# A change to a kernel

A Trainium2 kernel in raw Bass. Each change is traced through the code before it is run; then its result is given, and at the end why.

## The inputs

From the reference program:

~~~python
kernel_name = 'mk_metaformer_d1_conv_nhwc1024_r4_d81d26'
~~~

The reference program's inputs, by name, type and shape:

~~~text
x: float32 [1, 64, 32, 256]
L0_conv_pairs: float32 [1, 32, 32, 32]
L0_conv_ln_m_g: float32 [64]
L0_conv_ln_m_b: float32 [64]
L0_conv_ln_p_g: float32 [32]
L0_conv_ln_p_b: float32 [32]
L0_conv_Wq: float32 [64, 64]
L0_conv_Wk: float32 [64, 64]
L0_conv_Wv: float32 [64, 64]
L0_conv_Wg: float32 [64, 64]
L0_conv_bg: float32 [64]
L0_conv_Wb: float32 [32, 8]
L0_conv_Wo: float32 [64, 64]
L0_conv_bo: float32 [64]
L0_ffn_router_w: float32 [256, 8]
L0_ffn_router_b: float32 [8]
L0_ffn_gate_w: float32 [8, 256, 512]
L0_ffn_gate_b: float32 [8, 512]
L0_ffn_up_w: float32 [8, 256, 512]
L0_ffn_up_b: float32 [8, 512]
L0_ffn_down_w: float32 [8, 512, 256]
L0_ffn_down_b: float32 [8, 256]
~~~

## The kernel

This version passes the check below. Parts that the changes do not touch are left out, as marked.

~~~python
import concourse.bass as bass
from concourse import mybir
from contextlib import ExitStack
D_MODEL = 64
N_SEQ = 32
L_COL = 256
HEADS = 8
D_HEAD = D_MODEL // HEADS
P_DIM = 32
EXPERTS = 8
FF = 512
P = 128
N_HALF = N_SEQ // 2
QUADS = N_HALF // 4
L_HALF = L_COL // 2
GROUP = 4
CHUNK = 16
PAIR = 2 * CHUNK
PAIRS = L_COL // PAIR
TOK = CHUNK * N_SEQ
VCOL = D_HEAD + 1
Q_SCALE = float(D_HEAD) ** -0.5
TOKENS = D_MODEL * N_SEQ
TILES = TOKENS // P
TOP_K = 2
SLOTS = P
BLOCKS = (TOKENS * TOP_K + EXPERTS * (SLOTS - 1)) // SLOTS
BODY = (BLOCKS - 3) // 4
W_EXP = 2 * 2 * FF + (FF // P) * L_COL
# ... lines 30 to 32 left out
PIECE = ASSIGN // PIECES
EPS_COL = 1e-6
EPS_TOK = 1e-5
def build(nc, x, pairs, ln_m_g, ln_m_b, ln_p_g, ln_p_b, Wq, Wk, Wv, Wg, bg, Wb, Wo, bo,
          router_w, router_b, gate_w, gate_b, up_w, up_b, down_w, down_b, out):
    fp32, fp16, i32 = mybir.dt.float32, mybir.dt.float16, mybir.dt.int32
    ALU, ACT, AX = mybir.AluOpType, mybir.ActivationFunctionType, mybir.AxisListType
    ctx = ExitStack()
    with ctx:
        def sb(name, shape, dt=fp32):
            return ctx.enter_context(nc.sbuf_tensor(name, shape, dt))
        def sem(name):
            return ctx.enter_context(nc.semaphore(name))
        x_rows = sb("x_rows", [P, N_HALF, L_COL])
        z_stack = sb("z_stack", [P, L_COL, N_SEQ], fp16)
        w_exp = sb("w_exp", [P, EXPERTS * 2 * W_EXP], fp16)
        w_stage = sb("w_stage", [P, 3, W_PIECE])
        kq = sb("kq", [P, GROUP * TOK + 2 * TOK])
# ... lines 51 to 55 left out
        g_pre = sb("g_pre", [P, 2 * 4 * D_MODEL])
        att_n = sb("att_n", [P, 4, 2, D_MODEL])
# ... lines 58 to 62 left out
        ident_h = sb("ident_h", [P, P], fp16)
        ones_h = sb("ones_h", [P, P], fp16)
        w_hi = sb("w_hi", [P, 4 * D_MODEL], fp16)
        w_lo = sb("w_lo", [P, 4 * D_MODEL], fp16)
        bias_t = sb("bias_t", [64, 2 * P], fp16)
        pick = sb("pick", [64, P], fp16)
# ... lines 69 to 74 stand in the diff
        wo_half2 = sb("wo_half2", [P, 2, D_MODEL])
        center = gate[:, 1, 0:P]
# ... lines 77 to 84 stand in the diff
        q_sb = [kq[:, GROUP * TOK + TOK * i:GROUP * TOK + TOK * (i + 1)] for i in range(2)]
# ... lines 86 to 108 stand in the diff
        neg_mean = g_pre[:, 96:112]
# ... lines 110 to 119 stand in the diff
        minus_mean = gate[:, 1, P:2 * P]
        wo_half = g_pre[:, 128:192]
        z_flat = z_stack[:].rearrange("p l n -> p (l n)")
        z_stack_v = z_stack[:].rearrange("p (a l) (h n) -> p a l h n", a=2, h=2)
        xn = z_stack[:].rearrange("p l n -> p (l n)").bitcast(fp32).rearrange("p (n l) -> p n l", n=N_HALF)
# ... lines 125 to 184 left out
        def steps(eng, signal):
            count = [0]
            def step(ins):
                ins.then_inc(signal, 1)
                count[0] += 1
                eng.wait_ge(signal, count[0])
                return count[0]
# ... lines 192 to 200 stand in the diff
            rden_ready norm_ready gate_ready gate_one gated_ready x1_ready w_hi_done w_hi_pool w_lo_done
# ... lines 202 to 211 left out
        def _(sp):
# ... lines 213 to 225 left out
            def load_weights(e):
                parts = (gate_w[e].rearrange("(c p) i -> p c i", p=P), up_w[e].rearrange("(c p) i -> p c i", p=P),
                         down_w[e].rearrange("(c p) l -> p c l", p=P))
                for k in range(3):
                    if e >= 1:
                        if k < 2:
                            sp.wait_ge(s["w_hi_done"], 2 * (e - 1) + k + 1)
                        sp.wait_ge(s["w_lo_done"], 3 * (e - 1) + k + 1)
                    c = 2 if k < 2 else 4
# ... lines 235 to 248 stand in the diff
                if j >= 1 and j + 3 < PAIRS:
                    copy_tokens(j + 3)
                load_weights(j + 1)
            o_view = out[0:TOKENS, :].rearrange("(d h n) l -> h d n l", h=2, n=N_HALF)
            for part in range(2):
                sp.wait_ge(s["x1_ready"], 1 + PAIRS // 2 * (part + 1))
                cols = slice(L_HALF * part, L_HALF * (part + 1))
# ... lines 256 to 287 left out
        def _(pool):
            const = steps(pool, s["const_p"])
# ... lines 290 to 294 left out
            eye(ident_h[:])
            for h in range(2):
                rows = pick[32 * h:32 * h + 32, :].rearrange("p (u n) -> p u n", u=4)
                const(pool.memset(rows, 0.0))
                const(pool.affine_select(out=rows, in_=rows, compare_op=ALU.not_equal, fill=1.0, base=0,
# ... lines 300 to 311 stand in the diff
            for b in range(2):
                ones(pool.memset(v_t[:, b, :], 0.0))
# ... lines 314 to 324 stand in the diff
            def split_weights():
                prep(pool.tensor_tensor(w_lo[0:64, :], w_fold[0:64, :], w_hi[0:64, :], ALU.subtract))
# ... lines 327 to 344 stand in the diff
            def weights_low(e, pieces):
                for k in pieces:
                    pool.wait_ge(s["w_hi_done"], 2 * e + k + 1)
                    hi = w_exp[:, bass.ds(e * 2 * W_EXP + k * W_PIECE, W_PIECE)]
                    lo = w_exp[:, bass.ds(e * 2 * W_EXP + W_EXP + k * W_PIECE, W_PIECE)]
                    pool.tensor_tensor(lo, w_stage[:, k, :], hi, ALU.subtract).then_inc(s["w_lo_done"], 1)
# ... lines 351 to 440 left out
        def _(pe):
# ... lines 442 to 445 left out
            def fold_vectors():
                pe.wait_ge(s["par_in"], 16 * N_PAR)
# ... lines 448 to 452 left out
                for c in range(2):
# ... lines 454 to 521 stand in the diff
                pe.wait_ge(s["q_ready"], j + 1)
                for t in range(8):
                    for w, st in ((w_hi, True), (w_lo, False)):
                        mm = pe.matmul(bank[4][:, D_MODEL * t:D_MODEL * t + D_MODEL],
                                       z[:, P * t:P * t + P], w[:, 128:192], start=st, stop=not st)
                mm.then_inc(s["v_ps"], 1)
            def gates(j, z):
                pe.wait_ge(s["k_ready"], GROUP * (j + 1))
                for w, st in ((w_hi, True), (w_lo, False)):
                    for c in range(2):
                        mm = pe.matmul(bank[5][64 * c:64 * c + 64, :], w[:, 192:256],
# ... lines 533 to 535 left out
            def scores(j, par, first=False):
                pe.wait_ge(s["k_ready"], GROUP * (j + 1))
                if not first:
                    pe.wait_ge(s["sub_ready"], 2 * j)
                for c in range(2):
                    for g in range(2):
                        pe.matmul(bank[2 * c + g], pick[:],
                                  bias_t[:, P * g:P * g + P].unsqueeze(1).broadcast_to([64, 4, P]),
                                  start=True, stop=False, skip_group_check=True)
                for q in range(4):
                    for u in range(4):
                        i = 4 * q + u
                        for c in range(2):
                            for g in range(2):
                                r0 = 64 * c + 32 * g
                                mm = pe.matmul(bank[2 * c + g][32 * u:32 * u + 32, P * q:P * q + P],
                                               q_sb[par][r0:r0 + 32, 32 * i:32 * i + 32],
                                               k_exp[r0:r0 + 32, :, 32 * i:32 * i + 32],
                                               start=False, stop=True, skip_group_check=True)
                mm.then_inc(s["s_ps"], 1)
# ... lines 556 to 575 left out
            def project_out(j):
                pe.wait_ge(s["gated_ready"], j + 1)
                turned = att_t[:].rearrange("p (u q h n) -> p h q u n", u=4, q=4, h=2)
                for c in range(2):
                    for h in range(2):
                        mm = pe.matmul(bank[7][64 * h:64 * h + 64, 256 * c:256 * c + 256], wo_half2[:, c, :],
                                       turned[:, h], start=True, stop=True)
                mm.then_inc(s["wo_ps"], 1)
            def pe_step(j, par, first=False):
# ... lines 585 to 593 left out
                attend(j, 0, par, first=first)
# ... lines 595 to 606 stand in the diff
                pe_step(2 * i + 2, 0)
            def router_tokens(c, k):
                if c == 1:
                    pe.wait_ge(s["rt_sb"], k + 1)
                for t in range(4):
                    mm = pe.transpose(bank[k][:, P * t:P * t + P], x_rows[:, 4 * k + t, P * c:P * c + P], ident[:])
                mm.then_inc(s["rt_ps"], 1)
            def router_logits(c, k):
                pe.wait_ge(s["rt_sb"], 4 * c + k + 1)
                mm = pe.matmul(bank[4][32 * k:32 * k + 32, :], rw_pad[:, c, :], x_t[c][k], start=(c == 0),
# ... lines 617 to 666 left out
            GU = [[bank[0], bank[1]], [bank[2], bank[3]]]
            XT, HT, YB = bank[4], bank[5], bank[6]
# ... lines 669 to 743 left out
            pe_block(2 * BODY, 1, more=1)
# ... lines 745 to 793 stand in the diff
                    act.wait_ge(s["ones_ready"], N_ONES)
                if j >= 2:
                    act.wait_ge(s["av_ps"], 2 * (j - 1))
                for u in range(GROUP):
                    rows = slice(32 * u, 32 * u + 32)
                    act.activation(v_tile[j % 2][rows, :, :, u, 0:D_HEAD],
                                   bank[4][rows, :].rearrange("p (t h c) -> p t h c", t=8, h=HEADS),
                                   ACT.Copy).then_inc(s["v_ready"], 1)
            def gate_tanh(j):
# ... lines 803 to 805 left out
                act.activation(gate[:, j % 2, :], bank[5], ACT.Tanh, bias=gb_col, scale=0.5)\
                    .then_inc(s["gate_ready"], 1)
            def queries_out(j):
# ... lines 809 to 822 stand in the diff
                act.activation(s_exp[:, c, :, :], s_exp[:, c, :, :], ACT.Exp).then_inc(s["exp_ready"], 1)
            def weights_high(e, k):
                act.wait_ge(s[f"w_in{k}"], 16 * (e + 1))
                act.activation(w_exp[:, bass.ds(e * 2 * W_EXP + k * W_PIECE, W_PIECE)], w_stage[:, k, :],
                               ACT.Copy).then_inc(s["w_hi_done"], 1)
            def act_step(j):
# ... lines 829 to 836 left out
                if more:
# ... lines 838 to 845 stand in the diff
                act_step(j)
            def tokens_out(c, k):
                act.wait_ge(s["rt_ps"], 4 * c + k + 1)
                act.activation(x_t[c][k], bank[k][:], ACT.Copy).then_inc(s["rt_sb"], 1)
# ... lines 850 to 852 left out
            tokens_out(0, 3)
# ... lines 854 to 865 stand in the diff
            for n in range(TILES - 4):
# ... lines 867 to 873 stand in the diff
                    act.wait_ge(s["gu_ps"], 2 * (b - 1))
                act.activation(x_hi[par], bank[4][:, 0:L_COL].rearrange("p (c t) -> p c t", c=2),
                               ACT.Copy).then_inc(s["xh_ready"], 1)
# ... lines 877 to 907 left out
        def _(dve):
            step = steps(dve, s["dve_step"])
            n_v = [0]
# ... lines 911 to 923 stand in the diff
                    step(last)
# ... lines 925 to 934 stand in the diff
            step(dve.tensor_scalar(small_i[:, 1:2], small_i[:, 0:1], 3, 3, ALU.logical_shift_right, ALU.bitwise_and))
# ... lines 936 to 944 stand in the diff
                dve.wait_ge(s["stats_ready"], done + len(rows))
                for n in rows:
                    dve.bn_aggr(mv[:, n, :], bn[:, n, :]).then_inc(s["mean_ready"], 1)
            for q in range(QUADS):
# ... lines 949 to 1018 stand in the diff
                                  AX.X, ALU.max).then_inc(s["max_ready"], 1)
            def soften(j, c):
# ... lines 1021 to 1023 left out
                rows = "p g (a m) -> p (g a) m"
# ... lines 1025 to 1057 left out
            def dve_step(j):
# ... lines 1059 to 1068 left out
                soften(j, 1)
# ... lines 1070 to 1076 stand in the diff
            normalise(PAIRS - 1, 0)
# ... lines 1078 to 1080 left out
            dve.tensor_copy(rw_pad[:, :, 0:EXPERTS], rw_sb).then_inc(s["rw_ready"], 1)
# ... lines 1082 to 1086 left out
            for n in range(TILES // 2, TILES):
                dve.bn_stats(bn2[:, n, 0:6], x_rows[:, n, head]).then_inc(s["stats_ready"], 1)
            add_rows(PAIRS - 1)
            dve.wait_ge(s["x1_ready"], 1 + PAIRS)
            for n in range(TILES):
                dve.bn_stats(bn2[:, n, 6:12], x_rows[:, n, tail]).then_inc(s["stats_ready"], 1)
            dve.wait_ge(s["stats_ready"], 3 * TILES)
# ... lines 1094 to 1107 stand in the diff
            step(dve.tensor_scalar(spare_row, spare_row, float(TOKENS + 1), None, ALU.add))
            dve.wait_ge(s["lt_ps"], 1)
            all_experts = [P, TILES, EXPERTS]
            rev_b = rev_f.unsqueeze(1).broadcast_to(all_experts)
# ... lines 1112 to 1262 left out
~~~

## The check

Each version is built for the chip and then run in the instruction-level simulator with its race detector on. The run must end, and the outputs must be finite and agree with the reference within bounds. A version can fail by a data race, a semaphore race, a deadlock, NaN or inf, wrong values, a read of memory that it has not written, or a refusal by the build. The simulator fills memory that was never written with NaN and refuses most reads of bytes that still belong to an earlier tile.

## Change 1, to the kernel above

~~~diff
--- before.py
+++ after.py
@@ -69,6 +69,8 @@
         head_mask = sb("head_mask", [P, GROUP])
         kb_head = sb("kb_head", [P, GROUP])
         small = sb("small", [P, 218])
+        tok_s = sb("tok_s", [P, 2, 4, 32])
+        pair_c = sb("pair_c", [P, 64])
         small_i = sb("small_i", [P, 2], i32)
         maxes = sb("maxes", [P, 2, 2 * CHUNK])
         rden = sb("rden", [P, 2, 32])
@@ -77,8 +79,9 @@
         before = k_lo[:, 384:512]
         banks = ctx.enter_context(nc.psum_tensor("bank", [P, 8, 512], fp32))
         bank = [banks[:, i, :] for i in range(8)]
-        centred = [(bank[i], bank[i + 1]) for i in (0, 2, 6, 0)]
-        stacked = [(bank[i], bank[i + 1]) for i in (4, 4, 4, 6)]
+        order = (0, 2, 1, 3)
+        stages = [(h, q) for h in range(2) for q in order]
+        stacked = [bank[k] for k in range(QUADS)] + [bank[6 + k % 2] for k in range(QUADS)]
         et_flat = e_t[:].rearrange("p a b c -> p (a b c)")
         se_flat = s_exp[:].rearrange("p a b c -> p (a b c)")
         k_exp = kq[:, 0:GROUP * TOK].rearrange("p (h t) -> p h t", h=GROUP)
@@ -86,23 +89,28 @@
         z_pair = [z_two[:, i, :] for i in range(2)]
         qe_words = kq[:, 0:GROUP * TOK]
         ve_flat = v_flat[:, 0:3072]
-        spare = [w_exp[:, 2 * W_EXP * e:2 * W_EXP * (e + 1)].bitcast(fp32) for e in (EXPERTS - 2, EXPERTS - 1)]
-        z_words = spare[1][:, 0:2048]
-        par_flat = spare[1][:, 2048:]
+        spare = [w_exp[:, 2 * W_EXP * e:2 * W_EXP * (e + 1)].bitcast(fp32) for e in (EXPERTS - 3, EXPERTS - 2, EXPERTS - 1)]
+        z_words = spare[2][:, 0:2048]
+        par_flat = spare[2][:, 2048:]
         x_col = [t[:, 1024 * i:1024 * (i + 1)].rearrange("p (n l) -> p n l", n=4)
                  for t, i in ((et_flat, 0), (et_flat, 1), (z_words, 1))]
         x_col = [[t[:, n, :] for n in range(4)] for t in x_col]
         x_col.append([t[:, L_COL * n:L_COL * (n + 1)] for t in (gate[:, 0, :], att_t) for n in range(2)])
-        squares = [se_flat[:, 512 * h:512 * (h + 1)] for h in range(2)]
-        z_tok = [se_flat[:, 1024 + 512 * h:1024 + 512 * (h + 1)] for h in range(2)]
-        z_parts = [z_words.bitcast(fp16)[:, 1024 * h:1024 * (h + 1)].rearrange("p (t s d) -> p t s d", t=8, s=2) for h in range(2)]
+        squares = [se_flat[:, TOK * k:TOK * (k + 1)] for k in range(QUADS)]
+        z_tok = [kq[:, TOK * k:TOK * (k + 1)] for k in range(QUADS)]\
+            + [et_flat[:, TOK * k:TOK * (k + 1)] for k in range(QUADS)]
+        z_parts = [spare[0][:, TOK * k:TOK * (k + 1)] for k in range(6)]\
+            + [z_words[:, TOK * k:TOK * (k + 1)] for k in range(2)]
+        z_parts = [z.bitcast(fp16).rearrange("p (t s d) -> p t s d", t=8, s=2) for z in z_parts]
         w_raw = par_flat[:, 0:256]
         w_fold = par_flat[:, 256:512]
-        pair_g = par_flat[0:32, 512:544]
-        pair_b = par_flat[0:32, 544:576]
-        wb_sb = par_flat[0:32, 768:776]
-        pr = [spare[0][0:32, 1024 * i:1024 * (i + 1)].rearrange("p (i c) -> p i c", c=P_DIM) for i in range(3)]
-        pair_s = att_n[0:32].rearrange("p u c v -> p (u c v)")
+        pr = [spare[1][:, 256 * i:256 * (i + 1)].rearrange("p (i c) -> p i c", c=P_DIM) for i in range(2)]
+        pair_g, pair_b = pair_c[:, 0:1], pair_c[:, 1:2]
+        wb_sb = pair_c[:, 2:10]
+        pair_mv = pair_c[:, 16:32].rearrange("p (j s) -> p j s", s=2)
+        pair_sd, pair_r, pair_t = (pair_c[:, 32 + 8 * i:40 + 8 * i] for i in range(3))
+        eps_col, eps_tok = pair_c[:, 12:13], pair_c[:, 13:14]
+        bn_pair = g_pre[:, 320:368].rearrange("p (j s) -> p j s", s=6)
         bn = g_pre[:, 0:96].rearrange("p (n s) -> p n s", s=6)
         bn2 = g_pre[:, 128:320].rearrange("p (n s) -> p n s", s=12)
         mv = small[:, 0:32].rearrange("p (n s) -> p n s", s=2)
@@ -110,10 +118,10 @@
         g_col, b_col, bo_col, bg_col, qb_col, kb_col, vb_col, gb_col = (small[:, 144 + i:145 + i] for i in range(8))
         v_tile = [v_t[:, i, :].rearrange("p (t h b c) -> p t h b c", t=8, h=HEADS, b=GROUP) for i in range(2)]
         N_TABLES = 11
-        N_CONST, N_PAR, N_CENTER, N_ONES, N_PREP = 10, 18, 5, 2 + 2 * 4, 1 + 1 + 1 + 1 + 2
+        N_CONST, N_PAR, N_CENTER, N_ONES, N_PREP = 10, 18, 7, 2 + 2 * 4, 1 + 1 + 1 + 1 + 2
         var_col, sd_col, rs_col, tmp_col = (small[:, 32 + 16 * i:48 + 16 * i] for i in range(4))
-        sum_tok, var_tok, sd_tok = (small[:, 96 + 16 * i:112 + 16 * i] for i in range(3))
-        rs_tok, tmp_tok = (small[:, 160 + 16 * i:176 + 16 * i] for i in range(2))
+        sd_tok = small[:, 96:112]
+        sum_tok, sd_all, rs_tok, tmp_tok = ([tok_s[:, h, i, :] for h in range(2)] for i in range(4))
         rw_sb = small[:, 192:208].rearrange("p (c e) -> p c e", c=2)
         rb_row = small[:, 208:216]
         spare_row = small[:, 216:217]
@@ -192,9 +200,9 @@
             return step
         names = """
             const_p const_v z_in0 z_in1 dve_step x_in0 x_in1 x_in2 x_in3 par_in pairs_in pair_par_in r_in
-            w_in0 w_in1 w_in2 w_prep ones_ready pair_v pool_pair root_in root_out table_loaded
-            stats_ready mean_ready negm_ready xcol_dve xcol_act cen_ready sq_ready
-            ztok_ready zhi_ready zlo_ready zlo_last ztr_ready zst0 zst1 zst_last
+            w_in0 w_in1 w_in2 w_prep ones_ready pair_v pool_pair root_out table_loaded
+            stats_ready mean_ready negm_ready xcol_dve xcol_act cen_ready sq_ready sum_ready pair_stats
+            ztok_ready zhi_ready zlo_pool zlo_dve ztr_ready zst_act zst_dve
             pe_prep pe_bias vec_copied bias_copied
             q_ps k_ps v_ps g_ps s_ps av_ps at_ps wo_ps
             q_ready k_ready max_ready sub_ready exp_ready et_ready v_ready
@@ -235,14 +243,15 @@
                     sp.dma_start(w_stage[:, k, :].rearrange("p (c i) -> p c i", c=c),
                                  parts[k]).then_inc(s[f"w_in{k}"], 16)
             def copy_tokens(j):
+                if j == 4:
+                    sp.wait_ge(s["zst_dve"], 1 + QUADS)
                 if j >= 4:
                     sp.wait_ge(s["g_ps"], j - 1)
                 sp.dma_start(z_pair[j % 2], z_flat[:, PAIR * N_SEQ * j:PAIR * N_SEQ * (j + 1)])\
                     .then_inc(s[f"z_in{j % 2}"], 16)
             load_weights(0)
-            sp.wait_ge(s["zst_last"], 1)
-            sp.wait_ge(s["zst0"], QUADS)
-            sp.wait_ge(s["zst1"], QUADS - 1)
+            sp.wait_ge(s["zst_act"], QUADS - 1)
+            sp.wait_ge(s["zst_dve"], 1)
             copy_tokens(2)
             copy_tokens(3)
             for j in range(PAIRS - 1):
@@ -300,12 +309,11 @@
                                          pattern=[[0, 4], [-1, N_SEQ]], channel_multiplier=1))
             const(pool.memset(wo_half2[:], 0.0))
             const(pool.iota(small_i[:, 0:1], pattern=[[0, 1]], base=0, channel_multiplier=1))
-            mean_b = pair_s[:, 0:32].unsqueeze(2).broadcast_to([32, N_SEQ, P_DIM])
-            rstd_b = pair_s[:, 64:96].unsqueeze(2).broadcast_to([32, N_SEQ, P_DIM])
+            mean_b = pair_mv[:, :, 0:1].broadcast_to([P, 8, P_DIM])
+            rstd_b = pair_r.unsqueeze(2).broadcast_to([P, 8, P_DIM])
             pair = steps(pool, s["pool_pair"])
-            pool.wait_ge(s["pair_v"], 1)
+            pool.wait_ge(s["pair_stats"], 16)
             pair(pool.tensor_tensor(pr[0], pr[0], mean_b, ALU.subtract))
-            pair(pool.tensor_tensor(pr[1], pr[0], pr[0], ALU.mult))
             prep = steps(pool, s["w_prep"])
             prep(pool.memset(w_lo[64:128, :], 0.0))
             ones = steps(pool, s["ones_ready"])
@@ -314,11 +322,8 @@
             for t in v_tile:
                 for u in range(4):
                     ones(pool.memset(t[32 * u:32 * u + 32, :, :, u, D_HEAD], 1.0))
-            pool.wait_ge(s["pair_par_in"], 48)
-            pool.wait_ge(s["pair_v"], 2)
+            pool.wait_ge(s["pair_v"], 1)
             pair(pool.tensor_tensor(pr[0], pr[0], rstd_b, ALU.mult))
-            pair(pool.tensor_tensor(pr[0], pr[0], pair_g.unsqueeze(1).broadcast_to([32, N_SEQ, P_DIM]), ALU.mult))
-            pair(pool.tensor_tensor(pr[0], pr[0], pair_b.unsqueeze(1).broadcast_to([32, N_SEQ, P_DIM]), ALU.add))
             def prepare_weights():
                 pool.wait_ge(s["par_in"], 16 * N_PAR)
                 prep(pool.tensor_scalar(w_fold, w_raw, g_col, None, ALU.mult))
@@ -327,18 +332,13 @@
                 for b in range(2):
                     rows = slice(64 * b, 64 * b + 64)
                     prep(pool.tensor_scalar(wo_half2[rows, b, :], wo_half[rows, :], 0.5, None, ALU.mult))
-            for q in range(QUADS):
-                for h in range(2 if q < QUADS - 1 else 1):
-                    t = 2 * q + h
-                    pool.wait_ge(s["zhi_ready"], t + 1)
-                    pool.tensor_tensor(z_parts[h][:, :, 1, :], z_tok[h].rearrange("p (t d) -> p t d", t=8),
-                                       z_parts[h][:, :, 0, :], ALU.subtract).then_inc(s["zlo_ready"], 1)
-                if q == 0:
-                    prepare_weights()
-                if q == 1:
-                    prep(pool.tensor_copy(w_hi[:], w_fold))
-                if q == 2:
-                    split_weights()
+            prepare_weights()
+            prep(pool.tensor_copy(w_hi[:], w_fold))
+            split_weights()
+            for k in range(0, 2 * QUADS, 2):
+                pool.wait_ge(s["zhi_ready"], k + 1)
+                pool.tensor_tensor(z_parts[k][:, :, 1, :], z_tok[k].rearrange("p (t d) -> p t d", t=8),
+                                   z_parts[k][:, :, 0, :], ALU.subtract).then_inc(s["zlo_pool"], 1)
             def gate_plus_one(j):
                 pool.wait_ge(s["gate_ready"], j + 1)
                 pool.tensor_scalar(gate[:, j % 2, :], gate[:, j % 2, :], 1.0, None, ALU.add).then_inc(s["gate_one"], 1)
@@ -454,68 +454,61 @@
                     mm = pe.matmul(bank[7][:, 8:16], minus_mean, rw_sb[:, c, :], start=(c == 0), stop=(c == 1))
                 mm.then_inc(s["pe_prep"], 1)
             def pair_bias():
-                pe.wait_ge(s["pair_v"], 3)
-                out_v = bank[2][0:32, 0:HEADS * N_SEQ].rearrange("p (h i) -> p h i", i=N_SEQ)
+                pe.wait_ge(s["pair_v"], 2)
+                pe.wait_ge(s["pair_par_in"], 12 * 16)
                 for i in range(N_SEQ):
-                    mm = pe.matmul(out_v[:, :, i], pr[2][:, i, :], wb_sb, start=True, stop=True)
+                    rows = slice(32 * (i // 8), 32 * (i // 8) + 32)
+                    out_v = bank[6][rows, 0:64].rearrange("p (h i) -> p h i", i=8)
+                    mm = pe.matmul(out_v[:, :, i % 8], pr[1][rows, i % 8, :], wb_sb[rows, :], start=True, stop=True)
                 mm.then_inc(s["pe_bias"], 1)
-            def centre(q):
-                if q == 1:
-                    pe.wait_ge(s["xcol_act"], 4)
-                else:
-                    pe.wait_ge(s["xcol_dve"], 4 * max(q, 1))
-                if q == 0:
-                    pe.wait_ge(s["const_v"], N_CENTER)
-                for h in range(2):
+            def centre(k):
+                h, q = stages[k]
+                if k < QUADS:
+                    pe.wait_ge(s["xcol_act"] if q == 1 else s["xcol_dve"], {0: 4, 2: 8, 1: 4, 3: 10}[q])
                     if q == 3:
-                        pe.wait_ge(s["ztok_ready"], h + 1)
-                    for i in range(4):
-                        mm = pe.matmul(centred[q][h][:, P * i:P * i + P],
-                                       x_col[q][i][:, L_HALF * h:L_HALF * h + L_HALF], center,
-                                       start=True, stop=True)
-                    mm.then_inc(s["cen_ready"], 1)
-            def stack_tokens(q):
-                for h in range(2):
-                    if q == QUADS - 1 and h == 1:
-                        pe.wait_ge(s["zlo_last"], 1)
-                    else:
-                        pe.wait_ge(s["zlo_ready"], 2 * q + h + 1)
-                    if 1 <= q < QUADS - 1:
-                        pe.wait_ge(s[f"zst{h}"], q)
-                    dst = stacked[q][h][:].bitcast(fp16)
-                    for t in range(8):
-                        mm = pe.transpose(dst[:, P * t:P * t + P], z_parts[h][:, t, :, :].rearrange("p s d -> p (s d)"),
-                                          ident_h[:])
-                    mm.then_inc(s["ztr_ready"], 1)
+                        pe.wait_ge(s["xcol_act"], 6)
+                if k == QUADS + 2:
+                    pe.wait_ge(s["bias_copied"], 8)
+                if k == QUADS + 3:
+                    pe.wait_ge(s["vec_copied"], 1)
+                for i in range(4):
+                    mm = pe.matmul(bank[k][:, P * i:P * i + P], x_col[q][i][:, L_HALF * h:L_HALF * h + L_HALF],
+                                   center, start=True, stop=True)
+                mm.then_inc(s["cen_ready"], 1)
+            def stack_tokens(k):
+                pe.wait_ge(s["zlo_dve"] if k % 2 else s["zlo_pool"], k // 2 + 1)
+                if k >= QUADS:
+                    pe.wait_ge(s["ztok_ready"], 2 * QUADS)
+                if k >= QUADS + 2:
+                    pe.wait_ge(s["zst_dve"], k - QUADS)
+                dst = stacked[k].bitcast(fp16)
+                for t in range(8):
+                    mm = pe.transpose(dst[:, P * t:P * t + P], z_parts[k][:, t, :, :].rearrange("p s d -> p (s d)"),
+                                      ident_h[:])
+                mm.then_inc(s["ztr_ready"], 1)
             pe.wait_ge(s["const_p"], N_CONST)
             pe.wait_ge(s["const_v"], N_CENTER)
-            centre(0)
-            centre(1)
-            centre(2)
-            stack_tokens(0)
-            centre(3)
-            stack_tokens(1)
-            pe.wait_ge(s["ztok_ready"], 4)
             pair_bias()
-            pe.wait_ge(s["ztok_ready"], 6)
             fold_vectors()
-            stack_tokens(2)
-            stack_tokens(3)
+            for k in range(2 * QUADS):
+                centre(k)
+            for k in range(QUADS):
+                stack_tokens(k)
             def tokens_of(j, par):
                 return z_flat[:, PAIR * N_SEQ * j:PAIR * N_SEQ * (j + 1)] if isinstance(j, int) else z_pair[par]
             def project(j, z, first=False):
                 if first:
                     pe.wait_ge(s["w_prep"], N_PREP)
-                    pe.wait_ge(s["zst0"], QUADS)
-                    pe.wait_ge(s["zst1"], QUADS - 1)
-                    pe.wait_ge(s["zst_last"], 1)
+                    pe.wait_ge(s["zst_act"], QUADS - 1)
+                    pe.wait_ge(s["zst_dve"], 1)
                 else:
                     pe.wait_ge(s["v_ready"], GROUP * j)
                     pe.wait_ge(s["gate_ready"], j)
                 for k, ready in ((0, "q_ps"), (1, "k_ps")):
                     for w, st in ((w_hi, True), (w_lo, False)):
                         for c in range(2):
-                            mm = pe.matmul(bank[4 + k][64 * c:64 * c + 64, :], w[:, 64 * k:64 * k + 64],
+                            mm = pe.matmul(bank[k if first else 4 + k][64 * c:64 * c + 64, :],
+                                           w[:, 64 * k:64 * k + 64],
                                            z[:, TOK * c:TOK * c + TOK], start=st, stop=not st)
                     mm.then_inc(s[ready], 1)
             def values(j, z):
@@ -595,12 +588,14 @@
                 scores(j + 1, 1 - par)
                 gates(j + 1, z)
                 attend(j, 1, par)
-            pe.wait_ge(s["bias_copied"], 2)
             z = tokens_of(0, 0)
             project(0, z, first=True)
+            pe.wait_ge(s["ztok_ready"], 2 * QUADS)
             values(0, z)
+            for k in range(QUADS, 2 * QUADS):
+                stack_tokens(k)
+            scores(0, 0, first=True)
             gates(0, z)
-            scores(0, 0, first=True)
             pe_step(0, 0, first=True)
             with pe.Fori(0, PAIRS // 2 - 1) as i:
                 pe_step(2 * i + 1, 1)
@@ -745,49 +740,50 @@
             pe_block(2 * BODY + 1, 0, more=0)
         @block.scalar
         def _(act):
-            act.dma_start(pr[0], pairs[0]).then_inc(s["pairs_in"], 16)
-            act.dma_start(pair_g, ln_p_g.partition_broadcast(32)).then_inc(s["pair_par_in"], 16)
-            act.dma_start(pair_b, ln_p_b.partition_broadcast(32)).then_inc(s["pair_par_in"], 16)
-            act.dma_start(wb_sb, Wb).then_inc(s["pair_par_in"], 16)
-            def root(k, dst, src):
-                act.wait_ge(s["root_in"], k + 1)
-                act.activation(dst, src, ACT.Sqrt).then_inc(s["root_out"], 1)
-            def stack_out(q, h):
-                act.wait_ge(s["ztr_ready"], 2 * q + h + 1)
+            for i in range(4):
+                rows = slice(32 * i, 32 * i + 32)
+                act.dma_start(pr[0][rows, :, :], pairs[0, :, 8 * i:8 * i + 8, :]).then_inc(s["pairs_in"], 16)
+            for i in range(4):
+                rows = slice(32 * i, 32 * i + 32)
+                act.dma_start(pair_g[rows, :], ln_p_g.rearrange("(c a) -> c a", a=1)).then_inc(s["pair_par_in"], 16)
+                act.dma_start(pair_b[rows, :], ln_p_b.rearrange("(c a) -> c a", a=1)).then_inc(s["pair_par_in"], 16)
+                act.dma_start(wb_sb[rows, :], Wb).then_inc(s["pair_par_in"], 16)
+            act.wait_ge(s["pair_stats"], 16)
+            act.wait_ge(s["const_v"], N_CENTER)
+            act.activation(pair_sd, pair_mv[:, :, 1], ACT.Sqrt, bias=eps_tok).then_inc(s["root_out"], 1)
+            act.wait_ge(s["mean_ready"], N_HALF)
+            act.activation(sd_col, mv[:, :, 1], ACT.Sqrt, bias=eps_col).then_inc(s["root_out"], 1)
+            act.wait_ge(s["negm_ready"], 1)
+            for n in (4, 5, 6, 7, 14, 15):
+                act.activation(x_col[n // 4][n % 4], x_rows[:, n, :], ACT.Identity, bias=neg_mean[:, n:n + 1],
+                               scale=rs_col[:, n:n + 1]).then_inc(s["xcol_act"], 1)
+            def squared(k):
+                act.wait_ge(s["cen_ready"], k + 1)
+                if k >= QUADS:
+                    act.wait_ge(s["sum_ready"], k - QUADS + 1)
+                act.activation(squares[k % QUADS], bank[k], ACT.Square, scale=1.0 / 8).then_inc(s["sq_ready"], 1)
+            def token_roots(h):
+                act.wait_ge(s["sum_ready"], QUADS * (h + 1))
+                act.activation(sd_all[h], sum_tok[h], ACT.Sqrt, bias=eps_tok).then_inc(s["root_out"], 1)
+            def high_parts(k):
+                act.wait_ge(s["ztok_ready"], k + 1)
+                act.activation(z_parts[k][:, :, 0, :], z_tok[k].rearrange("p (t d) -> p t d", t=8),
+                               ACT.Copy).then_inc(s["zhi_ready"], 1)
+            def stack_out(k):
+                h, q = stages[k]
+                act.wait_ge(s["ztr_ready"], k + 1)
                 act.activation(z_stack_v[:, h, :, :, 4 * q:4 * q + 4],
-                               stacked[q][h][:].bitcast(fp16).rearrange("p (i h l) -> p l h i", i=4, h=2),
-                               ACT.Copy).then_inc(s[f"zst{h}"], 1)
-            root(0, pair_s[:, 96:128], pair_s[:, 32:64])
-            root(1, sd_col, var_col)
-            act.wait_ge(s["negm_ready"], 1)
-            for i in range(4):
-                n = 4 + i
-                act.activation(x_col[1][i], x_rows[:, n, :], ACT.Identity, bias=neg_mean[:, n:n + 1],
-                               scale=rs_col[:, n:n + 1]).then_inc(s["xcol_act"], 1)
-            def squared(q):
-                for h in range(2):
-                    act.wait_ge(s["cen_ready"], 2 * q + h + 1)
-                    if q >= 1:
-                        act.wait_ge(s["root_in"], q + 2)
-                    act.activation(squares[h], centred[q][h][:], ACT.Square).then_inc(s["sq_ready"], 1)
-            squared(0)
-            for q in range(QUADS):
-                root(q + 2, sd_tok, var_tok)
-                if q + 1 < QUADS:
-                    squared(q + 1)
-                if 1 <= q < QUADS - 1:
-                    stack_out(q - 1, 1)
-                for h in range(2):
-                    act.wait_ge(s["ztok_ready"], 2 * q + h + 1)
-                    if q >= 1:
-                        act.wait_ge(s["ztr_ready"], 2 * (q - 1) + h + 1)
-                    act.activation(z_parts[h][:, :, 0, :], z_tok[h].rearrange("p (t d) -> p t d", t=8),
-                                   ACT.Copy).then_inc(s["zhi_ready"], 1)
-                if q == QUADS - 1:
-                    stack_out(q - 1, 1)
-                if q >= 1:
-                    stack_out(q - 1, 0)
-            stack_out(QUADS - 1, 0)
+                               stacked[k].bitcast(fp16).rearrange("p (i h l) -> p l h i", i=4, h=2),
+                               ACT.Copy).then_inc(s["zst_act"], 1)
+            for k in range(QUADS):
+                squared(k)
+            token_roots(0)
+            for k in range(QUADS, 2 * QUADS):
+                squared(k)
+            for k in range(QUADS):
+                high_parts(k)
+            for k in range(QUADS - 1):
+                stack_out(k)
             def values_out(j):
                 act.wait_ge(s["v_ps"], j + 1)
                 if j == 0:
@@ -809,14 +805,14 @@
                 act.wait_ge(s["q_ps"], j + 1)
                 if j >= 2:
                     act.wait_ge(s["s_ps"], j - 1)
-                act.activation(q_sb[j % 2], bank[4], ACT.Identity, bias=qb_col, scale=Q_SCALE)\
+                act.activation(q_sb[j % 2], bank[4 if j else 0], ACT.Identity, bias=qb_col, scale=Q_SCALE)\
                     .then_inc(s["q_ready"], 1)
             def keys_out(j):
                 act.wait_ge(s["k_ps"], j + 1)
                 if j >= 1:
                     act.wait_ge(s["s_ps"], j)
                 for h in range(GROUP):
-                    act.activation(k_exp[:, h, :], bank[5], ACT.Identity, bias=kb_head[:, h:h + 1],
+                    act.activation(k_exp[:, h, :], bank[5 if j else 1], ACT.Identity, bias=kb_head[:, h:h + 1],
                                    scale=head_mask[:, h:h + 1]).then_inc(s["k_ready"], 1)
             def exps(j, c):
                 act.wait_ge(s["sub_ready"], 2 * j + c + 1)
@@ -838,8 +834,11 @@
                     values_out(j + 1)
                     gate_tanh(j + 1)
                 weights_high(j, 1)
+            token_roots(1)
             queries_out(0)
             keys_out(0)
+            for k in range(QUADS, 2 * QUADS):
+                high_parts(k)
             values_out(0)
             gate_tanh(0)
             for j in range(PAIRS):
@@ -854,12 +853,13 @@
             def normalised(n):
                 act.activation(xn[:, n, :], x_rows[:, n, :], ACT.Identity, bias=neg_mean[:, n:n + 1],
                                scale=rs_col[:, n:n + 1]).then_inc(s["xn_act"], 1)
-            act.activation(sd_tok[:, 1:2], sd_tok[:, 0:1], ACT.Sqrt).then_inc(s["table_loaded"], 1)
+            act.activation(sd_tok[:, 1:2], eps_tok, ACT.Sqrt).then_inc(s["table_loaded"], 1)
             tokens_out(1, 0)
             tokens_out(1, 1)
             tokens_out(1, 2)
             tokens_out(1, 3)
-            root(6, sd_col, var_col)
+            act.wait_ge(s["mean_ready"], 2 * TILES)
+            act.activation(sd_col, mv[:, :, 1], ACT.Sqrt, bias=eps_tok).then_inc(s["root_out"], 1)
             act.wait_ge(s["logit_ps"], 1)
             act.activation(logit_t, bank[4][:], ACT.Copy).then_inc(s["lt_ready"], 1)
             act.wait_ge(s["rs_ready"], 1)
@@ -867,7 +867,7 @@
                 normalised(n)
             act.wait_ge(s["shift_ready"], 1)
             act.activation(r_exp, r_exp, ACT.Exp).then_inc(s["prob_ready"], 1)
-            act.activation(sd_tok[:, 1:2], sd_tok[:, 0:1], ACT.Silu).then_inc(s["table_loaded"], 1)
+            act.activation(sd_tok[:, 1:2], eps_tok, ACT.Silu).then_inc(s["table_loaded"], 1)
             def tokens_high(b, par, first=False):
                 act.wait_ge(s["xt_ps"], b + 1)
                 if not first:
@@ -911,13 +911,12 @@
             def const(ins):
                 ins.then_inc(s["const_v"], 1)
                 n_v[0] += 1
-            def rsqrt(k, y, v, sd, t, ready):
+            def rsqrt(k, y, v, eps, sd, t, ready):
                 dve.wait_ge(s["root_out"], k + 1)
                 step(dve.reciprocal(y, sd))
-                step(dve.tensor_tensor(t, v, y, ALU.mult))
-                step(dve.tensor_tensor(t, t, y, ALU.mult))
-                step(dve.tensor_scalar(t, t, -0.5, 1.5, ALU.mult, ALU.add))
-                last = dve.tensor_tensor(y, y, t, ALU.mult)
+                step(dve.scalar_tensor_tensor(out=t, in0=v, scalar=eps, in1=y, op0=ALU.add, op1=ALU.mult))
+                step(dve.scalar_tensor_tensor(out=t, in0=t, scalar=-0.5, in1=y, op0=ALU.mult, op1=ALU.mult))
+                last = dve.scalar_tensor_tensor(out=y, in0=t, scalar=1.5, in1=y, op0=ALU.add, op1=ALU.mult)
                 if ready:
                     last.then_inc(ready, 1)
                 else:
@@ -925,10 +924,12 @@
             const(dve.memset(ones_h[:], 1.0))
             step(dve.memset(minus_mean, -1.0 / L_COL))
             const(dve.memset(center, 0.0))
-            dve.wait_ge(s["const_v"], 2)
+            const(dve.memset(eps_col, EPS_COL))
+            const(dve.memset(eps_tok, EPS_TOK))
+            dve.wait_ge(s["const_v"], 4)
             for h in range(2):
                 const(dve.memset(center[64 * h:64 * h + 64, 64 * h:64 * h + 64], -1.0 / D_MODEL))
-            dve.wait_ge(s["const_v"], 4)
+            dve.wait_ge(s["const_v"], 6)
             dve.wait_ge(s["const_p"], N_CONST)
             const(dve.tensor_tensor(center, center, ident[:], ALU.add))
             assert n_v[0] == N_CENTER
@@ -936,9 +937,12 @@
             step(dve.tensor_copy(small[:, 150:151], small_i[:, 1:2]))
             for h in range(GROUP):
                 step(dve.tensor_scalar(head_mask[:, h:h + 1], small[:, 150:151], float(h), None, ALU.is_equal))
-            dve.wait_ge(s["pairs_in"], 16)
-            step(dve.tensor_reduce(pair_s[:, 0:32], pr[0], AX.X, ALU.add))
-            dve.tensor_scalar(pair_s[:, 0:32], pair_s[:, 0:32], 1.0 / P_DIM, None, ALU.mult).then_inc(s["pair_v"], 1)
+            dve.wait_ge(s["pairs_in"], 64)
+            for i in range(8):
+                dve.bn_stats(bn_pair[:, i, :], pr[0][:, i, :]).then_inc(s["pair_stats"], 1)
+            dve.wait_ge(s["pair_stats"], 8)
+            for i in range(8):
+                dve.bn_aggr(pair_mv[:, i, :], bn_pair[:, i, :]).then_inc(s["pair_stats"], 1)
             def statistics(rows, done):
                 for n in rows:
                     dve.bn_stats(bn[:, n, :], x_rows[:, n, :]).then_inc(s["stats_ready"], 1)
@@ -949,70 +953,74 @@
                 dve.wait_ge(s[f"x_in{q}"], 32)
                 statistics(range(4 * q, 4 * q + 4), 4 * q)
                 if q == 1:
-                    dve.wait_ge(s["pool_pair"], 2)
-                    step(dve.tensor_reduce(pair_s[:, 32:64], pr[1], AX.X, ALU.add))
-                    dve.tensor_scalar(pair_s[:, 32:64], pair_s[:, 32:64], 1.0 / P_DIM, EPS_TOK, ALU.mult, ALU.add)\
-                        .then_inc(s["root_in"], 1)
-                    dve.wait_ge(s["root_in"], 1)
-                if q == 2:
-                    rsqrt(0, pair_s[:, 64:96], pair_s[:, 32:64], pair_s[:, 96:128], pair_s[:, 128:160], s["pair_v"])
-            dve.wait_ge(s["mean_ready"], N_HALF)
-            dve.tensor_scalar(var_col, mv[:, :, 1], EPS_COL, None, ALU.add).then_inc(s["root_in"], 1)
-            dve.wait_ge(s["root_in"], 2)
-            rsqrt(1, rs_col, var_col, sd_col, tmp_col, None)
+                    rsqrt(0, pair_r, pair_mv[:, :, 1], EPS_TOK, pair_sd, pair_t, s["pair_v"])
+            dve.wait_ge(s["pool_pair"], 2)
+            step(dve.transpose(pr[1].rearrange("p i c -> p (i c)"), pr[0].rearrange("p i c -> p (i c)")))
+            dve.wait_ge(s["pair_par_in"], 12 * 16)
+            dve.tensor_scalar(pr[1], pr[1], pair_g, pair_b, ALU.mult, ALU.add).then_inc(s["pair_v"], 1)
+            rsqrt(1, rs_col, mv[:, :, 1], EPS_COL, sd_col, tmp_col, None)
             dve.scalar_tensor_tensor(out=neg_mean, in0=mv[:, :, 0], scalar=-1.0, in1=rs_col, op0=ALU.mult,
                                      op1=ALU.mult).then_inc(s["negm_ready"], 1)
-            def columns(q):
-                for i in range(4):
+            def columns(q, count=4):
+                for i in range(count):
                     n = 4 * q + i
                     dve.tensor_scalar(x_col[q][i], x_rows[:, n, :], mv[:, n, 0:1], rs_col[:, n:n + 1],
                                       ALU.subtract, ALU.mult).then_inc(s["xcol_dve"], 1)
             columns(0)
             columns(2)
-            columns(3)
-            for q in range(QUADS):
-                for h in range(2):
-                    dve.wait_ge(s["sq_ready"], 2 * q + h + 1)
-                    step(dve.tensor_reduce(sum_tok[:, 8 * h:8 * h + 8], squares[h].rearrange("p (t d) -> p t d", t=8),
-                                           AX.X, ALU.add))
-                dve.tensor_scalar(var_tok, sum_tok, 1.0 / D_MODEL, EPS_TOK, ALU.mult, ALU.add)\
-                    .then_inc(s["root_in"], 1)
-                dve.wait_ge(s["root_in"], q + 3)
-                rsqrt(q + 2, rs_tok, var_tok, sd_tok, tmp_tok, None)
-                for h in range(2):
-                    if q >= 1:
-                        dve.wait_ge(s["zlo_ready"], 2 * (q - 1) + h + 1)
-                    r = rs_tok[:, 8 * h:8 * h + 8].unsqueeze(2).broadcast_to([P, 8, D_MODEL])
-                    dve.tensor_tensor(z_tok[h].rearrange("p (t d) -> p t d", t=8),
-                                      centred[q][h][:].rearrange("p (t d) -> p t d", t=8), r,
+            columns(3, 2)
+            dve.wait_ge(s["pe_bias"], 1)
+            bias_v = [bias_t[32 * i:32 * i + 32, :].rearrange("p (h i) -> p h i", i=N_SEQ) for i in range(2)]
+            for i in range(4):
+                rows, cols = slice(32 * i, 32 * i + 32), slice(8 * i, 8 * i + 8)
+                dve.tensor_copy(bias_v[0][:, :, cols], bank[6][rows, 0:64].rearrange("p (h i) -> p h i", i=8))\
+                    .then_inc(s["bias_copied"], 1)
+            dve.wait_ge(s["bias_copied"], 4)
+            for i in range(4):
+                rows, cols = slice(32 * i, 32 * i + 32), slice(8 * i, 8 * i + 8)
+                dve.tensor_tensor(bias_v[1][:, :, cols], bank[6][rows, 0:64].rearrange("p (h i) -> p h i", i=8),
+                                  bias_v[0][:, :, cols], ALU.subtract).then_inc(s["bias_copied"], 1)
+            dve.wait_ge(s["pe_prep"], 1)
+            step(dve.tensor_scalar(qb_col, bank[7][:, 0:1], Q_SCALE, None, ALU.mult))
+            step(dve.tensor_copy(kb_col, bank[7][:, 1:2]))
+            step(dve.tensor_scalar(kb_head[:], head_mask[:], kb_col, None, ALU.mult))
+            step(dve.tensor_copy(vb_col, bank[7][:, 2:3]))
+            step(dve.tensor_scalar(gb_col, bank[7][:, 3:4], bg_col, 0.5, ALU.add, ALU.mult))
+            dve.tensor_tensor(rw_sb, rw_sb, bank[7][:, 8:16].unsqueeze(1).broadcast_to([P, 2, EXPERTS]),
+                              ALU.add).then_inc(s["vec_copied"], 1)
+            def token_sums(h):
+                for k in range(QUADS * h, QUADS * (h + 1)):
+                    dve.wait_ge(s["sq_ready"], k + 1)
+                    dve.tensor_reduce(sum_tok[h][:, 8 * (k % QUADS):8 * (k % QUADS) + 8],
+                                      squares[k % QUADS].rearrange("p (t d) -> p t d", t=8),
+                                      AX.X, ALU.add).then_inc(s["sum_ready"], 1)
+            def token_norms(h):
+                dve.wait_ge(s["sum_ready"], QUADS * (h + 1))
+                rsqrt(2 + h, rs_tok[h], sum_tok[h], EPS_TOK, sd_all[h], tmp_tok[h], None)
+                for k in range(QUADS * h, QUADS * (h + 1)):
+                    r = rs_tok[h][:, 8 * (k % QUADS):8 * (k % QUADS) + 8].unsqueeze(2).broadcast_to([P, 8, D_MODEL])
+                    dve.tensor_tensor(z_tok[k].rearrange("p (t d) -> p t d", t=8),
+                                      bank[k].rearrange("p (t d) -> p t d", t=8), r,
                                       ALU.mult).then_inc(s["ztok_ready"], 1)
-                if q == 0:
-                    dve.wait_ge(s["pool_pair"], 5)
-                    dve.transpose(pr[2].rearrange("p i c -> p (i c)"), pr[0].rearrange("p i c -> p (i c)"))\
-                        .then_inc(s["pair_v"], 1)
-                if q == 3:
-                    dve.wait_ge(s["pe_prep"], 1)
-                    step(dve.tensor_scalar(qb_col, bank[7][:, 0:1], Q_SCALE, None, ALU.mult))
-                    step(dve.tensor_copy(kb_col, bank[7][:, 1:2]))
-                    step(dve.tensor_scalar(kb_head[:], head_mask[:], kb_col, None, ALU.mult))
-                    step(dve.tensor_copy(vb_col, bank[7][:, 2:3]))
-                    step(dve.tensor_scalar(gb_col, bank[7][:, 3:4], bg_col, 0.5, ALU.add, ALU.mult))
-                    dve.tensor_tensor(rw_sb, rw_sb, bank[7][:, 8:16].unsqueeze(1).broadcast_to([P, 2, EXPERTS]),
-                                      ALU.add).then_inc(s["vec_copied"], 1)
-                    dve.wait_ge(s["vec_copied"], 1)
-            dve.wait_ge(s["zhi_ready"], 2 * QUADS)
-            dve.tensor_tensor(z_parts[1][:, :, 1, :], z_tok[1].rearrange("p (t d) -> p t d", t=8),
-                              z_parts[1][:, :, 0, :], ALU.subtract).then_inc(s["zlo_last"], 1)
-            dve.wait_ge(s["pe_bias"], 1)
-            dve.tensor_copy(bias_t[0:32, :], bank[2][0:32, 0:256]).then_inc(s["bias_copied"], 1)
-            dve.wait_ge(s["bias_copied"], 1)
-            dve.tensor_tensor(bias_t[32:64, :], bank[2][0:32, 0:256], bias_t[0:32, :], ALU.subtract)\
-                .then_inc(s["bias_copied"], 1)
-            def last_tokens():
-                dve.wait_ge(s["ztr_ready"], 2 * QUADS)
-                dve.tensor_copy(z_stack_v[:, 1, :, :, 4 * (QUADS - 1):],
-                                stacked[QUADS - 1][1][:].bitcast(fp16).rearrange("p (i h l) -> p l h i", i=4, h=2))\
-                    .then_inc(s["zst_last"], 1)
+            def low_part(k):
+                dve.wait_ge(s["zhi_ready"], k + 1)
+                dve.tensor_tensor(z_parts[k][:, :, 1, :], z_tok[k].rearrange("p (t d) -> p t d", t=8),
+                                  z_parts[k][:, :, 0, :], ALU.subtract).then_inc(s["zlo_dve"], 1)
+            def stack_out(k):
+                h, q = stages[k]
+                dve.wait_ge(s["ztr_ready"], k + 1)
+                dve.tensor_copy(z_stack_v[:, h, :, :, 4 * q:4 * q + 4],
+                                stacked[k].bitcast(fp16).rearrange("p (i h l) -> p l h i", i=4, h=2))\
+                    .then_inc(s["zst_dve"], 1)
+            token_sums(0)
+            token_norms(0)
+            low_part(1)
+            low_part(3)
+            token_sums(1)
+            stack_out(3)
+            token_norms(1)
+            low_part(5)
+            low_part(7)
             def row_maxes(j, c):
                 dve.wait_ge(s["s_ps"], j + 1)
                 dve.tensor_reduce(maxes[:, c, :], banks[:, 2 * c:2 * c + 2, :].rearrange("p g (a m) -> p (g a) m", m=N_SEQ),
@@ -1070,7 +1078,8 @@
                 if j >= 1:
                     add_rows(j - 1)
                 turn(j, 1)
-            last_tokens()
+            for k in range(QUADS, 2 * QUADS):
+                stack_out(k)
             dve.sem_inc(s["x1_ready"], 1)
             for j in range(PAIRS):
                 dve_step(j)
@@ -1094,14 +1103,12 @@
             for n in range(TILES):
                 dve.bn_aggr(mv[:, n, :], bn2[:, n, :]).then_inc(s["mean_ready"], 1)
             dve.wait_ge(s["mean_ready"], 2 * TILES)
-            dve.tensor_scalar(var_col, mv[:, :, 1], EPS_TOK, None, ALU.add).then_inc(s["root_in"], 1)
-            dve.wait_ge(s["root_in"], 7)
             dve.wait_ge(s["route_p"], N_TABLES)
             step(dve.tensor_copy(iota_f, r_iota128))
             step(dve.tensor_copy(thr_f, r_thr))
             step(dve.tensor_copy(tid_f, r_tid))
             step(dve.tensor_copy(rev_f, r_rev))
-            rsqrt(6, rs_col, var_col, sd_col, tmp_col, None)
+            rsqrt(4, rs_col, mv[:, :, 1], EPS_TOK, sd_col, tmp_col, None)
             dve.scalar_tensor_tensor(out=neg_mean, in0=mv[:, :, 0], scalar=-1.0, in1=rs_col,
                                      op0=ALU.mult, op1=ALU.mult).then_inc(s["rs_ready"], 1)
             step(dve.tensor_copy(spare_row, small_i[:, 0:1]))
~~~

### Trace

1. Hunks in order.
 - New tiles `tok_s` [P,2,4,32] and `pair_c` [P,64]. `order`, `stages` and a new `stacked` replace `centred` and the old `stacked`.
 - `spare` gains expert 5. `z_tok`, `z_parts`, `squares`, `pr` and the pair views move; `bn_pair` is g_pre 320:368.
 - N_CENTER becomes 7; `sd_tok` moves to small 96:112.
 - Semaphores: `root_in`, `zst0`, `zst1`, `zst_last`, `zlo_ready`, `zlo_last` go; `sum_ready`, `pair_stats`, `zlo_pool`, `zlo_dve`, `zst_act`, `zst_dve` come.
 - SP: `copy_tokens` waits. Pool: pair normalisation, weight preparation, even low parts.
 - PE: `pair_bias`, `centre(k)` in bank k, `stack_tokens(k)`, first `project` in banks 0 and 1.
 - ACT: pair loads, roots, squares, high parts, stack copies, first q/k evacuation.
 - DVE: `rsqrt` with eps, pair statistics, bias copies, sums, norms, odd low parts, stack copies.

2. Views. `pair_c`: g 0, b 1, wb 2:10, eps 12 and 13, mv 16:32, sd 32:40, r 40:48, t 48:56; no overlap. W_EXP = 2048+1024 = 3072, so each `spare` is 3072 words. `z_parts[0..5]` fill spare[0] exactly; 6 and 7 take z_words 0:1024, while x_col[2] takes 1024:2048. `par_flat` keeps 1024 words. g_pre has 512 columns: bn 0:96, neg_mean 96:112, wo_half 128:192, bn_pair 320:368; disjoint. Growth is 1024+256 = 1280 bytes a partition; the total cannot be formed from the printed lines.

3. Constants. `const_v` gets 4 memsets (ones, center, two eps), 2 blocks, 1 add: 7, agreeing with the assert. ACT waits `const_v` N_CENTER before reading `eps_tok`, and queue order covers later eps reads.

4. Pair path. Four loads of `pr[0]` give 64 on `pairs_in`, which DVE awaits. bn_stats increments `pair_stats` to 8, DVE waits 8, bn_aggr takes it to 16. Pool and ACT wait 16. ACT root gives `root_out` 1; `rsqrt(0,...)` at q == 1 raises `pair_v` to 1. Pool multiplies (`pool_pair` 2); DVE waits 2 and transposes. Blocks of 32×32: pr[1][32b+c, i, m] = pr[0][32b+m, i, c]. Channel is now the partition, so `pair_g`, `pair_b` as [P,1] scalars are right. With `wb_sb` they load as 12 DMAs, and both DVE and PE wait 192. `pair_v` reaches 2, the count PE awaits. Does the Pool's wait form a cycle? DVE's rsqrt(0) comes before its wait on `pool_pair`; no.

5. `pair_bias`: row i uses rows 32*(i//8), lhsT and wb on the same rows, output at the same quadrant of bank 6. Do different row tiles collide in one bank? The Trainium skill's PSUM page warns about row tiles sharing a bank, and reports the measured error within one bank × quadrant; here each row tile writes only its own quadrant, so no pair shares one. Each output has start=True and nothing accumulates.

6. Bias copy. Block i of bank 6 goes to columns 8i:8i+8 of each head, giving the old h*32+i order. Four copies raise `bias_copied` to 4; DVE waits 4, then subtracts, reaching 8. The subtraction has one PSUM and one SBUF input, so the rule on SBUF inputs in different quadrants is not touched. PE's `centre(6)` waits 8 before overwriting bank 6; `centre(7)` waits `vec_copied` before bank 7. Later `scores` inherits that wait, so removing the old `bias_copied` 2 wait loses nothing.

7. `rsqrt`: t=(v+eps)·y; t=(−0.5t)·y; y=(t+1.5)·y, which is the Newton step. Squares use scale 1/8, thus x²/64, and the sum is the mean. `root_out` order on ACT is pair, column, token 0, token 1, final: indices 0,1,2,3,4 match the calls. The final root waits `mean_ready` 32.

8. Centre waits. `xcol_dve` goes 4, 8, 10; `xcol_act` 4, 6. Order q = 0,2,1,3 waits 4, 8, act 4, then 10 and act 6. ACT's n = 14, 15 fill x_col[3][2..3]; DVE's `columns(3, 2)` fills the other two. All covered.

9. Progress by hand. ACT squares 0..3, DVE sums to 4, ACT root 0. ACT squares 4..7 need `cen_ready` 8 and `sum_ready` up to 4: available, since PE runs all centres before any stacking. DVE norms give `ztok_ready` 4; ACT high parts 0..3; DVE low 1 and 3, Pool low 0 and 2; PE stacks 0..3. DVE sums 4..7, then `stack_out(3)` waits `ztr_ready` 4: reached. ACT copies 0..2, then `token_roots(1)` needs `sum_ready` 8, already on DVE's path. DVE norms 4..7 give `ztok_ready` 8. ACT `queries_out(0)` needs `q_ps`: project waits `zst_act` 3, `zst_dve` 1 and w_prep. Pool's w_prep precedes its low parts: 1+1+2+1+1 = 6 = N_PREP. High parts 4..7 follow, then DVE low 5 and 7. No cycle.

10. Second stacking. Banks 6, 7, 6, 7; k=6 waits `zst_dve` 2, k=7 waits 3. DVE order is stack_out 3 (1), 4 (2), 5 (3), so the correct bank has been read. PE also waits `ztok_ready` 8, so centred 6 and 7 are consumed. `values(0)` on bank 4 waits the same count.

11. Overwrites. z_tok[0..3] lie in k_exp; `keys_out(0)` follows all four stacks, hence all low parts. z_tok[4..7] lie over x_col[0] and [1]; they are written after `sum_ready` 8, so all centres have finished. Banks 0..3 restack only after their own low part, which follows DVE's read. `project` first writes banks 0 and 1 after stack copies 0..3; `scores` waits `k_ready` 4, which follows ACT's reads of banks 0 and 1.

12. Is z_stack complete where read? `stages` puts h=0 first, the first 128 columns; pairs 0..3 use 32 columns each, so only half 0. `copy_tokens(4)` waits `zst_dve` 5 = 1+4, the final DVE copy. ACT's static `range(PAIRS)` makes `4 if j else 0` a Python choice, agreeing with PE's `first`.

13. Could `attend(0)` overwrite bank 6 or 7 while DVE still reads the late stack? Its waits are left out. DVE's four stack copies precede `dve_step(0)`, and attention depends on DVE's maxes and subtraction; ScalarE and VectorE queues are strict FIFO by the Trainium skill's PSUM page. The printed chain `sub_ready`→`exps` supports the order.

14. Nothing printed fails. Riskiest is the reuse of banks 6 and 7, closed by `pe.wait_ge(s["zst_dve"], k - QUADS)` with the `ztok_ready`, `bias_copied` and `vec_copied` waits. Residual risk sits in left-out lines of `fold_vectors` and `attend`, and in the space total. The forecast is a pass.

Verdict before the run: it passes the check (chance of passing: 82 in 100).

### Result

The version passed the check. It also gave the right result on a Trainium2 chip.

## Why change 1 passed

A near version failed with a data race:

~~~text
PsumBankConflict: PSUM bank conflict (core 0): DVE READ(bank) and the earlier Activation READ(bank) both use PSUM bank 4, partitions 0-31, and nothing orders them: the earlier instruction is Activation instruction #42 and engine DVE is only synchronized with Activation instructions through #41.
Prior Instruction I-3654 : ACT Activation wait:S[q_ps]>=1 out=[dt.float32@kq_set+2048:[[3072, 128], [1, 512]]] in=[dt.float32@bank_set+2048:[[4096, 128], [1, 512]], dt.float32@small_set+148:[[218, 128], [1, 1]], 0.3535533905932738, 0] func=ActivationFunctionType.Identity  update:S[q_ready]++1
[cut]
~~~

From that version to this one (the hunks that bear on the fault; 3 others are left out):

~~~diff
--- before.py
+++ after.py
@@ -506,5 +508,6 @@
                     for w, st in ((w_hi, True), (w_lo, False)):
                         for c in range(2):
-                            mm = pe.matmul(bank[4 + k][64 * c:64 * c + 64, :], w[:, 64 * k:64 * k + 64],
+                            mm = pe.matmul(bank[k if first else 4 + k][64 * c:64 * c + 64, :],
+                                           w[:, 64 * k:64 * k + 64],
                                            z[:, TOK * c:TOK * c + TOK], start=st, stop=not st)
                     mm.then_inc(s[ready], 1)
@@ -588,4 +591,5 @@
             z = tokens_of(0, 0)
             project(0, z, first=True)
+            pe.wait_ge(s["ztok_ready"], 2 * QUADS)
             values(0, z)
             for k in range(QUADS, 2 * QUADS):
@@ -802,5 +806,5 @@
                 if j >= 2:
                     act.wait_ge(s["s_ps"], j - 1)
-                act.activation(q_sb[j % 2], bank[4], ACT.Identity, bias=qb_col, scale=Q_SCALE)\
+                act.activation(q_sb[j % 2], bank[4 if j else 0], ACT.Identity, bias=qb_col, scale=Q_SCALE)\
                     .then_inc(s["q_ready"], 1)
             def keys_out(j):
@@ -809,5 +813,5 @@
                     act.wait_ge(s["s_ps"], j)
                 for h in range(GROUP):
-                    act.activation(k_exp[:, h, :], bank[5], ACT.Identity, bias=kb_head[:, h:h + 1],
+                    act.activation(k_exp[:, h, :], bank[5 if j else 1], ACT.Identity, bias=kb_head[:, h:h + 1],
                                    scale=head_mask[:, h:h + 1]).then_inc(s["k_ready"], 1)
             def exps(j, c):
~~~

The weak place is the first projection. Bank 4 holds centred stage 4 until `token_norms(1)` multiplies `bank[k]` there on DVE, and `project(0, z, first=True)` waits only for `w_prep`, `zst_act` 3 and `zst_dve` 1, none of which covers that read.

This version writes the first q and k to `bank[k if first else 4 + k]`, that is banks 0 and 1, already drained by the stack copies, and ACT reads `bank[4 if j else 0]`. Bank 4 is first reused by `values(0, z)`, behind `pe.wait_ge(s["ztok_ready"], 2 * QUADS)`.

The near version put the first q in bank 4. Its message names ACT's read there after `q_ps` 1 (the output scaled by 0.3535 is `queries_out(0)`) and an unordered DVE read, likely `token_norms(1)`. ACT instruction #41 is then likely `token_roots(1)`, the last one DVE waits for through `root_out`. By the code, PE could also overwrite centred stage 4 before DVE used it.

The rule comes from the message and the Trainium skill's PSUM page alike: two engines must not access one bank and quadrant unordered, reads against reads included.

The trace in hindsight. The forecast was right. Steps 10 and 11 decided it: `values(0)` waits `ztok_ready` 8 before bank 4, and the first projection writes banks 0 and 1 after stack copies 0 to 3. The trace did not single out the bank 4 read pair of ACT and DVE, though those steps close it. Step 13 rested on the left-out lines of `attend`, and step 14 left those, `fold_vectors` and the space total open; the simulator pass settles these for the checker, and the chip run gave the right result. No second fault was named.

To carry over. When a pipeline reuses a PSUM bank for a new stage, list every engine that still reads the old contents, and check that the first new write, and so any other engine's read of it, waits on the last of those reads.
